# Expert weight addressing on the tensor engine through overlaid SBUF tensors resolved ahead of the matmuls, and a new order of work in the turn of the last expert tile

A Trainium2 kernel in raw Bass, reviewed for correctness before it was run.

## The reference

~~~python
import numpy as np
import jax
import jax.numpy as jnp
def _softmax(x, axis=-1):
    return jax.nn.softmax(x, axis=axis)
def _gelu(x):
    return jax.nn.gelu(x, approximate=True)
def _silu(x):
    return jax.nn.silu(x)
def _sigmoid(x):
    return jax.nn.sigmoid(x)
def _layernorm(x, axis=-1, eps=1e-05):
    m = jnp.mean(x, axis=axis, keepdims=True)
    v = jnp.var(x, axis=axis, keepdims=True)
    return (x - m) / jnp.sqrt(v + eps)
def _scatter_add(tgt, idx, src, axis=0):
    return tgt.at[idx].add(src)
def _segment_sum(src, seg, n):
    return jax.ops.segment_sum(src, seg, n)
kernel_name = 'mk_xattn_ffn_d1_seqx_r4_112bde'
def setup_inputs(seed: int=0):
    np.random.seed(seed)
    _w = jnp.asarray
    def _rec_inputs():
        import jax
        import jax.numpy as jnp
        _rk = jax.random.key(seed)
        x = -0.0005207 + 1.001 * jax.random.normal(jax.random.fold_in(_rk, 1), (32, 128, 256), jnp.float32)
        _lenS = 128 - jax.random.randint(jax.random.fold_in(_rk, 7), (32,), 0, max(1, 128 // 4) + 1, jnp.int32)
        _lenS2 = 128 - jax.random.randint(jax.random.fold_in(_rk, 8), (32,), 0, max(1, 128 // 4) + 1, jnp.int32)
        _ctx_1024P = jax.random.normal(jax.random.fold_in(_rk, 11), (32, 16, 256), jnp.float32)
        _ctx_1024c = jax.random.dirichlet(jax.random.fold_in(_rk, 511), 0.3 * jnp.ones((16,), jnp.float32), (32, 128))
        _ctx_1024t = jnp.einsum('bsk,bkd->bsd', _ctx_1024c, _ctx_1024P)
        _ctx_1024t = _ctx_1024t * jax.lax.rsqrt(jnp.mean(jnp.square(_ctx_1024t)) + 1e-12) * 0.953939
        ctx_1024 = -0.000514642 + 1.00011 * (_ctx_1024t + 0.3 * jax.random.normal(jax.random.fold_in(_rk, 611), (32, 128, 256), jnp.float32))
        return (x, ctx_1024)
    x, ctx_1024 = _rec_inputs()
    def _L0_xattn_setup():
        import jax, jax.numpy as jnp
        import numpy as np
        B, S, E, NH = (1, 512, 256, 8)
        DH = E // NH
        EPS = 1e-06
        LN_EPS = 1e-05
        key = jax.random.key(seed)
        ks = jax.random.split(key, 8)
        q = jax.random.normal(ks[0], (B, S, E), dtype=jnp.float32)
        k = jax.random.normal(ks[1], (B, S, E), dtype=jnp.float32)
        v = jax.random.normal(ks[2], (B, S, E), dtype=jnp.float32)
        scale = 1.0 / np.sqrt(3 * E)
        igate_w = jax.random.normal(ks[3], (NH, 3 * E), dtype=jnp.float32) * scale
        igate_b = jax.random.normal(ks[4], (NH,), dtype=jnp.float32) * 0.1
        fgate_w = jax.random.normal(ks[5], (NH, 3 * E), dtype=jnp.float32) * scale
        fgate_b = jnp.linspace(3.0, 6.0, NH, dtype=jnp.float32)
        out_w = 1.0 + 0.1 * jax.random.normal(ks[6], (E,), dtype=jnp.float32)
        return {'q': q, 'k': k, 'v': v, 'igate_w': igate_w, 'igate_b': igate_b, 'fgate_w': fgate_w, 'fgate_b': fgate_b, 'out_w': out_w}
    _L0_xattn_all = _L0_xattn_setup()
    _L0_xattn_in = {k: v for k, v in _L0_xattn_all.items() if k in ('igate_w', 'igate_b', 'fgate_w', 'fgate_b', 'out_w')}
    del _L0_xattn_all
    def _L0_ffn_setup():
        import jax, jax.numpy as jnp
        import numpy as np
        TOP_K = 2
        key = jax.random.key(seed)
        ks = jax.random.split(key, 6)
        B, S, D, F, E = (2, 512, 256, 1024, 8)
        sd = 1.0 / np.sqrt(D)
        sf = 1.0 / np.sqrt(F)
        return {'x': jax.random.normal(ks[0], (B, S, D), jnp.float32), 'gate_w': jax.random.normal(ks[1], (D, E), jnp.float32) * sd, 'w1': jax.random.normal(ks[2], (E, D, F), jnp.float32) * sd, 'b1': jax.random.normal(ks[3], (E, F), jnp.float32) * 0.01, 'w2': jax.random.normal(ks[4], (E, F, D), jnp.float32) * sf, 'b2': jax.random.normal(ks[5], (E, D), jnp.float32) * 0.01}
    _L0_ffn_all = _L0_ffn_setup()
    _L0_ffn_in = {k: v for k, v in _L0_ffn_all.items() if k in ('gate_w', 'w1', 'b1', 'w2', 'b2')}
    del _L0_ffn_all
    return {'x': x, 'ctx_1024': ctx_1024, 'L0_xattn_igate_w': _L0_xattn_in['igate_w'], 'L0_xattn_igate_b': _L0_xattn_in['igate_b'], 'L0_xattn_fgate_w': _L0_xattn_in['fgate_w'], 'L0_xattn_fgate_b': _L0_xattn_in['fgate_b'], 'L0_xattn_out_w': _L0_xattn_in['out_w'], 'L0_ffn_gate_w': _L0_ffn_in['gate_w'], 'L0_ffn_w1': _L0_ffn_in['w1'], 'L0_ffn_b1': _L0_ffn_in['b1'], 'L0_ffn_w2': _L0_ffn_in['w2'], 'L0_ffn_b2': _L0_ffn_in['b2']}
def reference(x, ctx_1024, L0_xattn_igate_w, L0_xattn_igate_b, L0_xattn_fgate_w, L0_xattn_fgate_b, L0_xattn_out_w, L0_ffn_gate_w, L0_ffn_w1, L0_ffn_b1, L0_ffn_w2, L0_ffn_b2):
    import jax
    import jax.numpy as jnp
    def _L0_xattn_ref(q, k, v, igate_w, igate_b, fgate_w, fgate_b, out_w):
        import jax, jax.numpy as jnp
        import numpy as np
        B, S, E, NH = (1, 512, 256, 8)
        DH = E // NH
        EPS = 1e-06
        LN_EPS = 1e-05
        Bq, Sq, Eq = q.shape
        nh = igate_b.shape[0]
        dh = Eq // nh
        gi = jnp.concatenate([q, k, v], axis=-1)
        ig = (gi @ igate_w.T + igate_b).transpose(0, 2, 1)
        fg = (gi @ fgate_w.T + fgate_b).transpose(0, 2, 1)
        qh = q.reshape(Bq, Sq, nh, dh).transpose(0, 2, 1, 3)
        kh = k.reshape(Bq, Sq, nh, dh).transpose(0, 2, 1, 3)
        vh = v.reshape(Bq, Sq, nh, dh).transpose(0, 2, 1, 3)
        log_f = jax.nn.log_sigmoid(fg)
        cs = jnp.cumsum(log_f, axis=-1)
        diff = cs[..., :, None] - cs[..., None, :]
        mask = jnp.tril(jnp.ones((Sq, Sq), dtype=bool))
        log_fg_mat = jnp.where(mask, diff, -jnp.inf)
        log_D = log_fg_mat + ig[..., None, :]
        max_log_D = jnp.max(log_D, axis=-1, keepdims=True)
        D = jnp.exp(log_D - max_log_D)
        qk = jnp.einsum('bhsd,bhtd->bhst', qh, kh) / jnp.sqrt(jnp.float32(dh))
        C = qk * D
        normalizer = jnp.maximum(jnp.abs(C.sum(-1, keepdims=True)), jnp.exp(-max_log_D))
        h = jnp.einsum('bhst,bhtd->bhsd', C / (normalizer + EPS), vh)
        mean = h.mean(-1, keepdims=True)
        var = ((h - mean) ** 2).mean(-1, keepdims=True)
        hn = (h - mean) / jnp.sqrt(var + LN_EPS)
        hn = hn * out_w.reshape(nh, dh)[None, :, None, :]
        return hn.transpose(0, 2, 1, 3).reshape(Bq, Sq, Eq)
    def _L0_ffn_ref(x, gate_w, w1, b1, w2, b2):
        import jax, jax.numpy as jnp
        import numpy as np
        TOP_K = 2
        B, S, D = x.shape
        T = B * S
        xf = x.reshape(T, D)
        gate_scores = jax.nn.softmax(xf @ gate_w, axis=-1)
        topk_scores, topk_idx = jax.lax.top_k(gate_scores, TOP_K)
        topk_scores = topk_scores / jnp.sum(topk_scores, axis=-1, keepdims=True)
        h = jax.nn.gelu(jnp.einsum('td,edf->etf', xf, w1) + b1[:, None, :], approximate=False)
        y = jnp.einsum('etf,efd->etd', h, w2) + b2[:, None, :]
        tok = jnp.arange(T)
        y_sel = y[topk_idx.T, tok[None, :]]
        out = jnp.einsum('kt,ktd->td', topk_scores.T, y_sel)
        return out.reshape(B, S, D)
    x = x + _L0_xattn_ref(_layernorm(x, axis=-1), ctx_1024, ctx_1024, L0_xattn_igate_w, L0_xattn_igate_b, L0_xattn_fgate_w, L0_xattn_fgate_b, L0_xattn_out_w)
    x = x + _L0_ffn_ref(_layernorm(x, axis=-1), L0_ffn_gate_w, L0_ffn_w1, L0_ffn_b1, L0_ffn_w2, L0_ffn_b2)
    return x
_drawn_inputs = setup_inputs
def setup_inputs(seed=0):
    import zlib
    import numpy as np
    out = dict(_drawn_inputs(seed))
    spreads = {}
    factors = {'L0_xattn_igate_b': 64.0, 'L0_ffn_b1': 8.0, 'L0_ffn_b2': 8.0}
    for name, (base, spread) in spreads.items():
        noise = np.random.default_rng([zlib.crc32(name.encode()), seed]).standard_normal(out[name].shape)
        drawn = base * np.exp(spread * noise) if base else spread * noise
        out[name] = jnp.asarray(drawn.astype(out[name].dtype))
    for name, factor in factors.items():
        out[name] = (out[name] * factor).astype(out[name].dtype)
    return out
~~~

## The kernel before

This version passed the check below.

Parts that the change does not touch are left out, as marked.

~~~python
from contextlib import ExitStack
import concourse.bass as bass
from concourse import mybir
ALU = mybir.AluOpType
ACT = mybir.ActivationFunctionType
AX = mybir.AxisListType.X
F32 = mybir.dt.float32
F16 = mybir.dt.float16
BF16 = mybir.dt.bfloat16
I32 = mybir.dt.int32
P = 128
R = 2 * P
EPS = 1e-6
LN_EPS = 1e-5
BIG = 1e30
HUGE = 1e20
W_SCALE = 64.0
class Chain:
    def __init__(self, sem, per_step):
        self.sem, self.per_step, self.base, self.n = sem, per_step, 0, 0
    def begin(self, step, n=0):
        self.base, self.n = step * self.per_step, n
# ... lines 23 to 30 left out
    def end(self, n=None):
        assert self.n == (self.per_step if n is None else n), (self.n, self.per_step)
def build(nc, x, ctx_in, igate_w, igate_b, fgate_w, fgate_b, out_w, gate_w, w1, b1, w2, b2, out):
    NB, S, D = x.shape
    NH = igate_b.shape[0]
    DH = D // NH
    HG = P // DH
    KC = D // P
    NE, _, F = w1.shape
    FC = F // P
    SB = 4
    NSTEP = NB // SB
    T = NB * S
    G = SB * NH
    QK_SCALE = float(DH) ** -0.5
    assert S == P and D == KC * P and NH == KC * HG and NSTEP % 2 == 0
    NT = (2 * T + NE * (R - 1)) // R
    NBIG = 2 * T // R
    NV = 2 * NE
    REGION = T + R
    PAD_ROW = NE * REGION
    TABLE = PAD_ROW + R
    ROW = D + P // 8
    F_TOK, F_REV, F_LESS, F_SECOND = D, D + 1, D + 2, D + 3
    LOOP_TURNS = (NBIG - 3) // 4
    EARLY = 13
    EARLY_STEPS = 5
    LATE = NT - EARLY
    LATE_BIG = NBIG - EARLY
    assert NT == NBIG + NE - 1 and R == 2 * P and NE % 2 == 0
    LOOP_FIRST = EARLY // 4
    assert EARLY_STEPS * SB * S * 2 // R - (NE - 1) >= EARLY and EARLY == 4 * LOOP_FIRST + 1
    HALVES = ((0, 0), (0, 1), (1, 0))
    DVE_NEXT, DVE_GATES, DVE_HERE, DVE_LAST, ACT_NEXT, ACT_HERE, ACT_LAST = 11, 2, 8, 8, 1, 1, 1
    DVE_CHOOSE, DVE_RECORDS = 9, 7
    DVE_SPLIT = 3
    xs_dram = x.rearrange("(g j) s d -> g s j d", j=SB)
    ctx_dram = ctx_in.rearrange("(g j) s d -> g s j d", j=SB)
    out_dram = out.rearrange("(g j) s d -> g s j d", j=SB)
    out_rows = out.rearrange("b s d -> (b s) d")
    table = nc.dram_tensor("expert_rows", (TABLE, ROW), F32, kind="Internal").ap()
    w1_dram = w1.rearrange("e (k p) f -> (e k) p f", p=P)
    w2_dram = w2.rearrange("e (h c p) d -> (e h) p c d", h=2, p=P)
    NPIECE = NE * 4
    PW = 1024
    assert NPIECE == NB and F == PW and FC * D == 2 * PW
    with ExitStack() as ctx:
        def sb(name, shape, dt=F32):
            return ctx.enter_context(nc.sbuf_tensor(name, shape, dt))
        def sem(name):
            return ctx.enter_context(nc.semaphore(name))
        w1s = sb("w1_halves", [P, NE, 2, KC, F], F16)
        w2s = sb("w2_halves", [P, NE, 2, FC, D], F16)
        xbuf = sb("x_slots", [P, 2, SB, D])
        xin = xbuf[:, 0, :, :]
        xres = xbuf[:, 1, :, :]
        ctxb = sb("ctx_slots", [P, SB, D])
        xfn = sb("xf_rows", [P, 2, SB, ROW])
        vaug = sb("v_centred_and_one", [P, 2, SB, NH, DH + 1])
        qkT = sb("q_and_k_halves", [P, 2, SB, 2, 2 * KC, P], F16)
        E = sb("decay_slots", [P, SB, NH, P])
        Hs = sb("h_slots", [P, SB, NH, DH + 1])
        work = sb("work", [P, SB, D])
        stage = sb("weight_stage", [P, 2, PW])
        ident = sb("ident", [P, P])
        tri = sb("tri", [P, P])
        tri_s = sb("tri_strict", [P, P], BF16)
        ones = sb("ones", [P, P], BF16)
        low = sb("low", [3 * G, 1])
        ident_h = sb("ident_bf16", [P, P], BF16)
        minus_h = sb("minus_ident_f16", [P, P], F16)
        never = sb("minus_big_above", [P, P], BF16)
        meanw = sb("minus_mean_of_head", [P, P], F16)
        pick = sb("pick_head", [3 * G, G], BF16)
        unpick = sb("minus_pick_head", [3 * G, G], BF16)
        runs = sb("a_and_running_max", [3 * G, 2, P])
        parts = sb("three_parts", [3 * G, 2, 2, P], BF16)
        outw = sb("out_w_rows", [P, D])
        gbias = sb("gate_bias_rows", [P, 2, NH])
        wraw = E[0:2 * NH, 0, :, :].rearrange("p a c -> p (a c)")[:, 0:3 * D]
        wgr = E[:, 2, 0, 0:6 * KC * NH].rearrange("p (c o) -> p c o", c=3 * KC)
        graw = E[:, 3, 0, 0:2 * NH].rearrange("p (a h) -> p a h", a=2)
        b1raw = E[0:NE * FC, 1, 0, :]
        gwr = E[:, 3, 1, 0:KC * NE].rearrange("p (k e) -> p k e", k=KC)
        wg = sb("gate_w_halves", [P, 2, 2 * KC, 2 * NH], F16)
        gw = sb("router_w_halves", [P, 2, KC, NE], F16)
        b1T = sb("b1_turned", [P, NE, FC])
        revidx = sb("rev_index", [P, SB, NE])
        ebase = sb("expert_base", [P, NE])
        h_flat = sb("routing_work", [P, 3 * SB * NE])
# ... lines 121 to 126 left out
        def listed(n):
            list_at[0] += n
            return ctxb[:, :, :].rearrange("p j d -> p (j d)")[:, list_at[0] - n:list_at[0]]
        rowi, exi, lim, rev = (listed(NT) for n in range(4))
        rowi, exi = rowi.bitcast(I32), exi.bitcast(I32)
# ... lines 132 to 136 left out
        over = listed(1)
        xT = sb("xf_halves_turned", [P, 2, SB, KC, P], F16)
        b2r = qkT[:, 0, :, :, :, :].rearrange("p j w c t -> p (j w c t)").bitcast(F32).rearrange(
            "p (e d) -> p e d", e=NE)
# ... lines 141 to 190 left out
        ps_s = ctx.enter_context(nc.psum_tensor("scores", [P, HG, 512], F32))
        ps_h = ctx.enter_context(nc.psum_tensor("pv", [P, 512], F32))
        ps_m = ctx.enter_context(nc.psum_tensor("gate_bank", [P, 512], F32))
        ps_x = ctx.enter_context(nc.psum_tensor("route_bank", [P, 512], F32))
        ps_t = ctx.enter_context(nc.psum_tensor("turn_bank", [P, 512], F32))
# ... lines 196 to 288 left out
        SCATTERED = SB * 16
        def number(step):
            return step[0] * 2 + step[1]
        def some(step, n):
            return not (isinstance(step[0], int) and number(step) < n)
        def run_steps(body, eng):
            steps = [None] * 3 + [divmod(g, 2) for g in range(NSTEP)] + [None] * 3
# ... lines 296 to 298 left out
        NEXT_LAST, LAST = divmod(NSTEP - 2, 2), divmod(NSTEP - 1, 2)
        SLOTS_FULL = [(EARLY_STEPS + 1 - n) // 2 for n in range(2)]
        SLOT = (R // P) * ROW
        x_slots = [stage[:, :, :].rearrange("p a f -> p (a f)")[:, s * SLOT:(s + 1) * SLOT] for s in range(3)]
        xg = [x.rearrange("p (b w) -> p b w", w=ROW) for x in x_slots + [v_old[:, 0:SLOT]]]
        hf = E[:, 0:2, :, :].rearrange("p a c t -> p (a c t)")
        hh = [x.rearrange("p (w c t) -> p w c t", w=2, c=FC) for x in (
            E[:, 2:4, :, :].rearrange("p a c t -> p (a c t)").bitcast(F16),
            qkT[:, 1, :, :, :, :].rearrange("p j w c t -> p (j w c t)"))]
        xh = xin.rearrange("p j d -> p (j d)").bitcast(F16).rearrange("p (a w c t) -> p a w c t", a=2, w=2, c=KC)
        v_last = vaug[:, 1, :, :, :].rearrange("p j h e -> p (j h e)")
        yo = [v_last[:, b * 2 * D:(b + 1) * 2 * D].rearrange("p (b d) -> p b d", d=D) for b in range(2)]
# ... lines 311 to 313 left out
        FQ = FC // 4
# ... lines 315 to 330 left out
        class Turn:
            def __init__(self, i, u):
                self.i, self.u = i, u
                self.t = u if isinstance(i, int) and i == 0 else i * 4 + u
            def rows(self, ahead):
                return P if isinstance(self.t, int) and self.t + ahead >= NBIG else R
            def slot(self, ahead):
                return (self.u + ahead) % 4
            def landed(self, ahead, dmas=1):
                return (self.i + ((self.u + ahead) // 4 + 1)) * (16 * dmas)
        def late_turns(eng, turn):
            with eng.Fori(LOOP_FIRST, LOOP_TURNS) as i:
# ... lines 343 to 346 left out
        with nc.Block() as block:
            @block.sync
            def _(sp):
# ... lines 350 to 437 left out
                def load(tr, ahead):
                    k = tr.slot(ahead)
                    row = sp.value_load(rowi[0:1, bass.ds(tr.t + ahead, 1)], min_val=0, max_val=PAD_ROW)
                    sp.dma_start(xg[k], table[bass.ds(row, R), :].rearrange("(b p) w -> p b w", p=P)).then_inc(
                        s_gx[k], 16)
                def next_rows(t):
# ... lines 444 to 446 left out
                    load(tr, 4)
                def turn(tr, first, left):
                    if left > 4:
                        sp.wait_ge(s_xT, tr.t + 1)
                        sp.wait_ge(s_id, tr.t + 1)
# ... lines 452 to 474 left out
                for e in range(NE):
                    clear(bass.ds(sp.value_load(ends[0:1, e:e + 1], min_val=e * REGION, max_val=e * REGION + T), R))
                sp.wait_ge(s_tl2, 2)
                for p in range(2):
# ... lines 479 to 486 left out
            def _(pool):
# ... lines 488 to 564 left out
                def add_rows(tr):
# ... lines 566 to 574 left out
                    pool.sem_inc(s_af, 1)
                def turn(tr, first, left):
                    add_rows(tr)
                pool.wait_ge(s_pv, (NSTEP - 1) * SB)
# ... lines 579 to 591 left out
            def _(act):
# ... lines 593 to 908 left out
                run_steps(body, act)
                def gelu(tr, expert, q, first):
                    if not first:
                        act.wait_ge(s_hh, tr.t * 4 + (q - 3))
# ... lines 913 to 918 left out
                    ins.then_inc(s_ge, 1)
                def turn(tr, first, left):
                    if not left > 0:
                        return
# ... lines 923 to 960 left out
                expert = act.value_load(exi[0:1, 4:5], min_val=0, max_val=NE - 1)
                gelu(Turn(0, 4), expert, 0, False)
                xf_turned(last, 0)
                gelu(Turn(0, 4), expert, 1, False)
                xf_low(last, 0)
                gelu(Turn(0, 4), expert, 2, False)
                xf_turned(last, 1)
                gelu(Turn(0, 4), expert, 3, False)
                xf_low(last, 1)
                turn(Turn(0, 5), False, NT)
# ... lines 971 to 978 left out
            def _(pe):
# ... lines 980 to 982 left out
                def turn(step, j):
# ... lines 984 to 991 left out
                    for c in range(KC):
                        pe.matmul(ps_s[:, j, c * P:(c + 1) * P], xin[:, j, c * P:(c + 1) * P], ident[:, :],
                                  is_transpose=True, start=(c == 0), stop=False)
                    for c in range(KC):
                        ins = pe.matmul(ps_s[:, j, (KC + c) * P:(KC + c + 1) * P], ctxb[:, j, c * P:(c + 1) * P],
                                        ident[:, :], is_transpose=True, start=False, stop=(c == KC - 1))
                    ins.then_inc(s_tq, 1)
                def q_left(step, j):
                    pe.wait_ge(s_te, number(step) * SB + j + 1)
                    pe.matmul(ps_s[:, j, :], minus_h[:, :], qkT[:, step[1], j, 0, :, :].rearrange("p c t -> p (c t)"),
                              start=False, stop=True, skip_group_check=True).then_inc(s_qs, 1)
                def xf_left(step, r):
                    pe.wait_ge(s_xe, number(step) * (SB // 2) + r + 1)
                    pe.matmul(ps_x[:, :], minus_h[:, :], xT[:, 0, 2 * r:2 * r + 2, :, :].rearrange("p j c t -> p (j c t)"),
                              start=False, stop=True, skip_group_check=True).then_inc(s_xs, 1)
                def decay_args(step, j, r):
                    g = number(step)
                    if j == 0 and r == 0:
                        pe.wait_ge(s_sp, g + 1)
                    if j + r or some(step, 1):
                        pe.wait_ge(s_ee, g * (2 * SB) + (2 * j + r))
                    first = j * NH + r * HG
                    pe.matmul(ps_t[:, :], parts[:, step[1], 0, :],
                              pick[:, first:first + HG].unsqueeze(2).broadcast_to([3 * G, HG, P]),
                              start=True, stop=False)
                    for u in range(HG):
                        pe.matmul(ps_t[:, u * P:(u + 1) * P],
                                  unpick[:, first + u:first + u + 1].broadcast_to([3 * G, P]),
                                  parts[:, step[1], 1, :], start=False, stop=False)
                    pe.matmul(ps_t[:, :], ident_h[:, :], never[:, :].unsqueeze(1).broadcast_to([P, HG, P]),
                              start=False, stop=True).then_inc(s_ar, 1)
                def gates(step):
                    g = number(step)
                    if some(step, 1):
                        pe.wait_ge(s_mld, g)
                    else:
                        pe.wait_ge(s_cd, 1)
                    pe.wait_ge(s_ql, g * SB + SB)
# ... lines 1030 to 1036 left out
                def log_f_sum(step):
                    g = number(step)
                    pe.wait_ge(s_ls, g + 1)
                    pe.matmul(ps_cs, tri[:, :], lsg[:, :, :].rearrange("p j h -> p (j h)"),
                              start=True, stop=True).then_inc(s_cs, 1)
                def turn_a(step):
                    g = number(step)
# ... lines 1044 to 1050 left out
                def scores(step, j):
                    g = number(step)
                    if j == 0:
                        turned = 1 if isinstance(g, int) and g == NSTEP - 1 else 2
                        pe.wait_ge(s_ql, g * SB + turned * SB)
                    if j or some(step, 1):
# ... lines 1057 to 1064 left out
                def stream(n):
                    for _ in range(n):
                        pe.matmul(ps_h[:, :], ident_h[:, :], never[:, :].unsqueeze(1).broadcast_to([P, SB, P]),
                                  start=True, stop=True)
                def stream_between(step, n):
                    g = number(step)
# ... lines 1071 to 1073 left out
                def bank_free(step, j):
# ... lines 1075 to 1077 left out
                    if j == 0:
                        centred = 1 if g == NSTEP - 1 else 2
                        pe.wait_ge(s_vc, (g + centred) * 2)
                def stream_before(step, j, n):
                    bank_free(step, j)
                    stream(n)
                def centre(step, r):
# ... lines 1085 to 1092 left out
                    for n in range(2):
                        j = 2 * r + n
                        pe.matmul(ps_h[:, n * D:n * D + D], ident[:, :], ctxb[:, j, :], start=True, stop=False)
                        for c in range(KC):
                            for a in range(2):
# ... lines 1098 to 1100 left out
                def times_v(step, j):
# ... lines 1102 to 1104 left out
                    for u in range(KC):
                        for k in range(HG):
                            h = u * HG + k
                            if k % 2 == 0:
                                pe.matmul(ps_h[:, P + P + 16:512], ident_h[:, :],
                                          never[:, 0:120].unsqueeze(1).broadcast_to([P, 2, 120]), start=True, stop=True)
                            ins = pe.matmul(ps_h[:, h * (DH + 1):(h + 1) * (DH + 1)], E[:, j, k * KC + u, :],
                                            vaug[:, step[1], j, h, :], start=True, stop=True)
                    ins.then_inc(s_pv, 1)
                def turn_xf(step, r):
# ... lines 1115 to 1118 left out
                    elif some(step, 1):
                        pe.wait_ge(s_rec, g)
                    else:
                        pe.wait_ge(s_cd, 1)
                    for j in range(2):
                        for c in range(KC):
                            ins = pe.matmul(ps_x[:, (j * KC + c) * P:(j * KC + c + 1) * P],
                                            xfn[:, step[1], 2 * r + j, c * P:(c + 1) * P], ident[:, :],
                                            is_transpose=True, start=(j == 0 and c == 0), stop=(j == 1 and c == KC - 1))
                    ins.then_inc(s_xt, 1)
                def logits(step):
# ... lines 1130 to 1152 left out
                def turn_weights():
                    pe.wait_ge(s_const, 16 * (2 * HG + 5))
                    for c in range(3 * KC):
                        ins = pe.transpose(ps_x[:, 16 * c:16 * c + 16], wraw[:, c * P:(c + 1) * P],
                                           ident[0:2 * NH, 0:2 * NH])
                    ins = pe.transpose(ps_x[:, 256:256 + NE * FC], b1raw, ident[0:NE * FC, 0:NE * FC])
                    ins.then_inc(s_wt, 1)
                def body(last, step, nxt, after):
# ... lines 1161 to 1316 left out
                    turn(S3, 2)
                    decay_args(S2, 0, 0)
                    turn_max(S2)
                    q_left(S3, 0)
                    turn(S3, 3)
                    q_left(S3, 1)
                    decay_args(S2, 0, 1)
                    turn_xf(S0, 1)
                    q_left(S3, 2)
                    centre(S3, 0)
                    q_left(S3, 3)
                    xf_left(S0, 1)
                    decay_args(S2, 1, 0)
                    scores(S2, 0)
                    logits(S0)
                    decay_args(S2, 1, 1)
                    gates(S3)
                    scores(S2, 1)
                    decay_args(S2, 2, 0)
                    centre(S3, 1)
                    ranks(S0)
                    decay_args(S2, 2, 1)
                    times_v(S2, 0)
                    decay_args(S2, 3, 0)
                    scores(S2, 2)
                    times_v(S2, 1)
                    decay_args(S2, 3, 1)
                first_steps()
                run_steps(body, pe)
                def turn_rows(tr, ahead):
                    pe.wait_ge(s_gx[tr.slot(ahead)], tr.landed(ahead))
                    for c in range(KC):
                        for b in range(tr.rows(ahead) // P):
                            ins = pe.transpose(ps_xt[:, c * R + b * P:c * R + b * P + P],
                                               xg[tr.slot(ahead)][:, b, c * P:(c + 1) * P], ident[:, :])
                    ins.then_inc(s_xT, 1)
                def layer1(tr, expert, first, quarters=range(4)):
                    for f in range(quarters[0] * FQ, (quarters[-1] + 1) * FQ):
                        if f % FQ == 0 and not first:
                            pe.wait_ge(s_ge, tr.t * 4 + (f // FQ - 3))
                        o = ps_s[:, f // FQ, (f % FQ) * R:(f % FQ) * R + tr.rows(0)]
                        n = 0
                        for a, parts in ((0, (0, 1)), (1, (0,))):
                            for k in range(KC):
                                w = w1s[:, bass.ds(expert, 1), a, k, f * P:(f + 1) * P].rearrange("p a f -> p (a f)")
                                for b in parts:
                                    ins = pe.matmul(o, w, xh[:, tr.slot(0) % 2, b, k, 0:tr.rows(0)], start=(n == 0),
                                                    stop=(n == 3 * KC - 1))
                                    n += 1
                        if f % FQ == FQ - 1:
                            ins.then_inc(s_l1, 1)
                def layer2(tr, expert, quarters=range(4)):
                    k = tr.slot(-1)
                    for f in range(quarters[0] * FQ, (quarters[-1] + 1) * FQ):
                        if f % FQ == 0:
                            pe.wait_ge(s_hh, tr.t * 4 + (f // FQ - 3))
                        for n, (a, b) in enumerate(HALVES):
                            w = w2s[:, bass.ds(expert, 1), b, f, :].rearrange("p a d -> p (a d)")
                            for c in range(tr.rows(-1) // P):
                                ins = pe.matmul(ps_y[k % 2][:, c * D:(c + 1) * D],
                                                hh[k % 2][:, a, f, c * P:(c + 1) * P], w,
                                                start=(f == 0 and n == 0 and c == 0),
                                                stop=(f == FC - 1 and n == 2 and c == tr.rows(-1) // P - 1))
                    if quarters[-1] == 3:
                        ins.then_inc(s_l2, 1)
                def expert_of(t):
                    return pe.value_load(exi[0:1, bass.ds(t, 1)], min_val=0, max_val=NE - 1)
                def tile_turn(tr, first, left, beside=()):
                    beside = iter(tuple(beside) + (None,) * 8)
                    def routing():
                        op = next(beside)
                        if op is not None:
                            op[0](*op[1:])
                    if not first:
                        previous = expert_of(tr.t - 1)
                    if left > 0:
                        expert = expert_of(tr.t)
                        pe.wait_ge(s_xh, tr.t + 1)
                        if left > 1:
                            turn_rows(tr, 1)
                        for q in range(4):
                            layer1(tr, expert, first, (q,))
                            routing()
                    if not first:
                        pe.wait_ge(s_y, tr.t * 2 + (Y0 - 4))
                        for q in range(4):
                            layer2(tr, previous, (q,))
                            routing()
                pe.sem_inc(s_l2, L20)
                sixth, last = NEXT_LAST, LAST
                scores(last, 3)
                stream_before(last, 2, 3)
                times_v(last, 2)
                pe.wait_ge(s_tl, 2)
                pe.wait_ge(s_ee, NSTEP * (2 * SB))
                turn_rows(Turn(0, 0), 0)
                stream_before(last, 3, 3)
                times_v(last, 3)
                tile_turn(Turn(0, 0), True, NT, ((turn_xf, sixth, 0), (xf_left, sixth, 0), (turn_xf, sixth, 1)))
                pe.wait_ge(s_hev, NSTEP * SB)
                pe.wait_ge(s_mld, NSTEP)
                tile_turn(Turn(0, 1), False, NT, ((xf_left, sixth, 1), (logits, sixth)))
                tile_turn(Turn(0, 2), False, NT, (None, (ranks, sixth)))
                tile_turn(Turn(0, 3), False, NT)
                tile_turn(Turn(0, 4), False, NT, ((turn_xf, last, 0), (xf_left, last, 0), (turn_xf, last, 1),
                                                  (xf_left, last, 1), (logits, last)))
                tile_turn(Turn(0, 5), False, NT, (None, None, (ranks, last)))
                for n in range(6, EARLY):
                    tile_turn(Turn(0, n), False, NT)
                pe.wait_ge(s_tl2, 2)
                late_turns(pe, tile_turn)
            @block.vector
            def _(dve):
                dve.wait_ge(s_cp, 21)
                def refine(c, var, y, t):
                    c.link(dve, dve.tensor_tensor(t, y, y, ALU.mult))
                    c.link(dve, dve.scalar_tensor_tensor(out=t, in0=t, scalar=-0.5, in1=var, op0=ALU.mult, op1=ALU.mult))
                    c.link(dve, dve.scalar_tensor_tensor(out=y, in0=t, scalar=1.5, in1=y, op0=ALU.add, op1=ALU.mult))
                def stats(c, src, parts, mean_var, var_eps, ready):
                    for j in range(SB):
                        c.inc(dve.bn_stats(parts[:, j, :], src[:, j, :]))
                    c.wait(dve)
                    dve.sem_inc(s_held, 1)
                    for j in range(SB):
                        c.inc(dve.bn_aggr(mean_var[:, j, :], parts[:, j, :]))
# ... lines 1442 to 1494 left out
                def split(step):
# ... lines 1496 to 1502 left out
                    c.link(dve, dve.tensor_copy(to, runs[:, :, :]))
                    left = runs[0:2 * G, :, :]
                    c.link(dve, dve.tensor_tensor(left, left, to[0:2 * G, :, :], ALU.subtract))
                    c.link(dve, dve.tensor_copy(to[0:2 * G, :, :], left))
                    rest = to[G:2 * G, :, :]
                    dve.tensor_tensor(rest, runs[G:2 * G, :, :], rest, ALU.subtract).then_inc(s_sp, 1)
# ... lines 1509 to 1518 left out
                def weights_low(step, n):
# ... lines 1520 to 1522 left out
                    if half == 0:
                        hi, lo = (w1s[:, bass.ds(e, 1), a, k, :].rearrange("p a f -> p (a f)") for a in range(2))
                    else:
                        hi, lo = (w2s[:, bass.ds(e, 1), a, k * (FC // 2):(k + 1) * (FC // 2), :].rearrange("p a c d -> p (a c d)")
                                  for a in range(2))
                    dve.scalar_tensor_tensor(out=lo, in0=stage[:, half, :], scalar=W_SCALE, in1=hi, op0=ALU.mult,
# ... lines 1529 to 1586 left out
                def wide(ap):
                    return ap.unsqueeze(2).broadcast_to([P, SB, NE])
                def choose(step):
                    g, c = number(step), c_cho
# ... lines 1591 to 1594 left out
                    c.link(dve, dve.scalar_tensor_tensor(out=key[:, :, :], in0=dl[:, :, :], scalar=0.0,
                                                         in1=revidx[:, :, :], op0=ALU.is_equal, op1=ALU.mult))
                    first = xfn[:, step[1], :, F_REV]
                    c.link(dve, dve.tensor_reduce(first, key[:, :, :], AX, ALU.max))
                    c.link(dve, dve.tensor_tensor(chosen[:, 0, :, :], key[:, :, :], wide(first), ALU.is_equal))
                    c.link(dve, dve.scalar_tensor_tensor(out=dl2[:, :, :], in0=chosen[:, 0, :, :], scalar=-BIG,
                                                         in1=dl[:, :, :], op0=ALU.mult, op1=ALU.add))
# ... lines 1602 to 1662 left out
                def constants():
# ... lines 1664 to 1666 left out
                    for a in range(2):
                        c_cd.inc(dve.tensor_copy(gbias[:, a, :].rearrange("p (k u) -> p k u", u=KC),
                                                 graw[:, a, :].rearrange("p (u k) -> p k u", u=KC)))
                    c_cd.inc(dve.tensor_copy(b1T[:, :, :], ps_x[:, 256:256 + NE * FC].rearrange("p (e c) -> p e c", e=NE)))
                    c_cd.inc(dve.tensor_copy(revidx[:, :, :], it_rev[:, :, :]))
                    c_cd.inc(dve.tensor_copy(ebase[:, :], it_base[:, :]))
# ... lines 1673 to 1865 left out
                def row_fields(tr, ahead):
                    k = tr.slot(ahead)
                    dve.wait_ge(s_gx[k], tr.landed(ahead))
                    dve.wait_ge(s_af, tr.t + (ahead + FREE0 - 3))
                    one = [a[:, bass.ds(tr.t + ahead, 1)] for a in (rev, lim)]
                    dve.scalar_tensor_tensor(out=part[:, k, :], in0=xg[k][:, :, F_REV], scalar=one[0],
                                             in1=xg[k][:, :, F_LESS], op0=ALU.is_equal, op1=ALU.mult).then_inc(s_gp, 1)
                    dve.scalar_tensor_tensor(out=ids[:, k, :], in0=past[:, :], scalar=one[1],
                                             in1=xg[k][:, :, F_TOK].bitcast(I32), op0=ALU.subtract,
                                             op1=ALU.max).then_inc(s_gp, 1)
                    dve.wait_ge(s_gp, tr.t * 2 + (ahead + 1) * 2)
                    dve.tensor_tensor(gate[:, k, :], xg[k][:, :, F_SECOND], part[:, k, :], ALU.subtract).then_inc(s_id, 1)
                def split_rows(tr, ahead):
                    dve.wait_ge(s_xT, tr.t + (ahead + 1))
                    n = tr.rows(ahead)
                    src = ps_xt[:, :].rearrange("p (c t) -> p c t", c=KC)[:, :, 0:n]
                    hi, lo = (xh[:, tr.slot(ahead) % 2, w, :, 0:n] for w in range(2))
                    dve.tensor_copy(hi, src).then_inc(s_xhi, 1)
                    dve.wait_ge(s_xhi, tr.t + (ahead + 1))
                    dve.tensor_tensor(lo, src, hi, ALU.subtract).then_inc(s_xh, 1)
                def split_gelu(tr, q):
                    dve.wait_ge(s_ge, tr.t * 4 + (q + 1))
                    src = hf[:, q * FQ * R:(q + 1) * FQ * R].rearrange("p (c t) -> p c t", c=FQ)
                    src = src[:, :, 0:tr.rows(0)]
                    hi, lo = (hh[tr.slot(0) % 2][:, a, q * FQ:(q + 1) * FQ, 0:tr.rows(0)] for a in range(2))
                    dve.tensor_copy(hi, src).then_inc(s_hhi, 1)
                    dve.wait_ge(s_hhi, tr.t * 4 + (q + 1))
                    dve.tensor_tensor(lo, src, hi, ALU.subtract).then_inc(s_hh, 1)
                def gate_rows(tr, expert):
                    k = tr.slot(-1)
                    dve.wait_ge(s_l2, tr.t + L20)
                    for b in range(tr.rows(-1) // P):
                        dve.scalar_tensor_tensor(
                            out=yo[k][:, b, :], in0=ps_y[k % 2][:, b * D:(b + 1) * D], scalar=1.0 / W_SCALE,
                            in1=b2r[:, bass.ds(expert, 1), :].rearrange("p a d -> p (a d)"), op0=ALU.mult,
                            op1=ALU.add).then_inc(s_yb, 1)
                    for b in range(tr.rows(-1) // P):
                        dve.wait_ge(s_yb, tr.t * 2 + (b - 1))
                        dve.tensor_scalar(yo[k][:, b, :], yo[k][:, b, :], gate[:, k, b:b + 1], None,
                                          ALU.mult).then_inc(s_y, 1)
                    if tr.rows(-1) < R:
                        dve.sem_inc(s_yb, 1)
                        dve.wait_ge(s_y, tr.t * 2 + (Y0 - 1))
                        dve.sem_inc(s_y, 1)
                def turn(tr, first, left, beside=()):
                    if first:
                        row_fields(tr, 0)
                        split_rows(tr, 0)
                    else:
                        expert = dve.value_load(exi[0:1, bass.ds(tr.t - 1, 1)], min_val=0, max_val=NE - 1)
                    if left > 1:
                        if not first:
                            dve.wait_ge(s_l1, tr.t * 4)
                        split_rows(tr, 1)
                        row_fields(tr, 1)
                    for routing in beside:
                        routing[0](*routing[1:])
                    if left > 0:
                        if not first:
                            dve.wait_ge(s_l2, tr.t + (L20 - 1))
                        for q in range(4):
                            split_gelu(tr, q)
                    if not first:
                        gate_rows(tr, expert)
                def start_of(t):
                    return dve.value_load(exi[0:1, bass.ds(t, 1)], min_val=0, max_val=NE - 1)
                dve.sem_inc(s_y, Y0)
                sixth, last = NEXT_LAST, LAST
                x1_norm(sixth)
                c_of(last, 3)
                row_fields(Turn(0, 0), 0)
                split_rows(Turn(0, 0), 0)
                h_norm(last)
                split_rows(Turn(0, 0), 1)
                row_fields(Turn(0, 0), 1)
                h_scaled(last)
                h_weighted(last)
                x1_of(last)
                for q in range(4):
                    split_gelu(Turn(0, 0), q)
                dve.wait_ge(s_b2, 16)
                turn(Turn(0, 1), False, NT, ((choose, sixth), (x1_stats, last)))
                turn(Turn(0, 2), False, NT, ((records, sixth), (x1_norm, last)))
                turn(Turn(0, 3), False, NT)
                turn(Turn(0, 4), False, NT)
                choose(last)
                turn(Turn(0, 5), False, NT)
                records(last)
                turn(Turn(0, 6), False, NT)
                late_list0()
                turn(Turn(0, 7), False, NT)
                late_list1()
                turn(Turn(0, 8), False, NT)
                late_list2()
                for n in range(9, EARLY - 1):
                    turn(Turn(0, n), False, NT)
                dve.wait_ge(s_tl2, 2)
                turn(Turn(0, EARLY - 1), False, NT)
                late_turns(dve, turn)
_INS = ["x", "ctx_1024", "L0_xattn_igate_w", "L0_xattn_igate_b", "L0_xattn_fgate_w", "L0_xattn_fgate_b",
        "L0_xattn_out_w", "L0_ffn_gate_w", "L0_ffn_w1", "L0_ffn_b1", "L0_ffn_w2", "L0_ffn_b2"]
def kernel(**inputs):
# ... lines 1968 to 1972 left out
    for name in _INS:
        a = np.ascontiguousarray(inputs[name])
        arrays[f"in_{name}"] = a
        args.append(nc.dram_tensor(f"in_{name}", a.shape, mybir.dt.from_np(a.dtype), kind="ExternalInput").ap())
    shape = arrays["in_x"].shape
    args.append(nc.dram_tensor("out_rows", shape, F32, kind="ExternalOutput").ap())
    build(nc, *args)
    r = run_bass_kernel_spmd(nc, [arrays], core_ids=[0])
    return r.results[0]["out_rows"]
~~~

## The change

The tensor engine should not spend time on address arithmetic between matmuls. Each weight piece gets its own SBUF tensor laid over `w1_halves` or `w2_halves`, indexed only by `expert * W_STEP`, and `find_w1` / `find_w2` lower those addresses before the engine waits for its data. In the turn of the last tile, the previous tile's second layer moves between the two halves of the first layer. The vector engine gates that tile's rows in the same place, so the tail of the kernel overlaps better.

~~~diff
--- before.py
+++ after.py
@@ -78,10 +78,19 @@
         def sb(name, shape, dt=F32):
             return ctx.enter_context(nc.sbuf_tensor(name, shape, dt))
         def sem(name):
             return ctx.enter_context(nc.semaphore(name))
+        w1_home = -(-nc.sbuf_base // 32) * 32
         w1s = sb("w1_halves", [P, NE, 2, KC, F], F16)
+        w2_home = -(-nc.sbuf_base // 32) * 32
         w2s = sb("w2_halves", [P, NE, 2, FC, D], F16)
+        W_STEP = 2 * KC * F
+        assert W_STEP == 2 * FC * D and w1_home % 32 == 0 and w2_home == w1_home + NE * W_STEP * 2
+        def same_piece(name, home, first, width):
+            return nc.alloc_sbuf_tensor_at(name, [P, (NE - 1) * W_STEP + width], F16, offset=home + first * 2)
+        w1_piece = [[[same_piece(f"w1_of_{a}{k}{f}", w1_home, (a * KC + k) * F + f * P, P) for f in range(FC)]
+                     for k in range(KC)] for a in range(2)]
+        w2_piece = [[same_piece(f"w2_of_{b}{f}", w2_home, (b * FC + f) * D, D) for f in range(FC)] for b in range(2)]
         xbuf = sb("x_slots", [P, 2, SB, D])
         xin = xbuf[:, 0, :, :]
         xres = xbuf[:, 1, :, :]
         ctxb = sb("ctx_slots", [P, SB, D])
@@ -1349,17 +1358,30 @@
                         for b in range(tr.rows(ahead) // P):
                             ins = pe.transpose(ps_xt[:, c * R + b * P:c * R + b * P + P],
                                                xg[tr.slot(ahead)][:, b, c * P:(c + 1) * P], ident[:, :])
                     ins.then_inc(s_xT, 1)
+                def w1_of(expert, a, k, f):
+                    return w1_piece[a][k][f][:, bass.ds(expert * W_STEP, P)]
+                def w2_of(expert, b, f):
+                    return w2_piece[b][f][:, bass.ds(expert * W_STEP, D)]
+                def find_w1(expert):
+                    for f in range(FC):
+                        for a in range(2):
+                            for k in range(KC):
+                                pe.lower_ap(w1_of(expert, a, k, f), for_matmul_weights=True)
+                def find_w2(expert):
+                    for f in range(FC):
+                        for b in range(2):
+                            pe.lower_ap(w2_of(expert, b, f))
                 def layer1(tr, expert, first, quarters=range(4)):
                     for f in range(quarters[0] * FQ, (quarters[-1] + 1) * FQ):
                         if f % FQ == 0 and not first:
                             pe.wait_ge(s_ge, tr.t * 4 + (f // FQ - 3))
                         o = ps_s[:, f // FQ, (f % FQ) * R:(f % FQ) * R + tr.rows(0)]
                         n = 0
                         for a, parts in ((0, (0, 1)), (1, (0,))):
                             for k in range(KC):
-                                w = w1s[:, bass.ds(expert, 1), a, k, f * P:(f + 1) * P].rearrange("p a f -> p (a f)")
+                                w = w1_of(expert, a, k, f)
                                 for b in parts:
                                     ins = pe.matmul(o, w, xh[:, tr.slot(0) % 2, b, k, 0:tr.rows(0)], start=(n == 0),
                                                     stop=(n == 3 * KC - 1))
                                     n += 1
@@ -1370,9 +1392,9 @@
                     for f in range(quarters[0] * FQ, (quarters[-1] + 1) * FQ):
                         if f % FQ == 0:
                             pe.wait_ge(s_hh, tr.t * 4 + (f // FQ - 3))
                         for n, (a, b) in enumerate(HALVES):
-                            w = w2s[:, bass.ds(expert, 1), b, f, :].rearrange("p a d -> p (a d)")
+                            w = w2_of(expert, b, f)
                             for c in range(tr.rows(-1) // P):
                                 ins = pe.matmul(ps_y[k % 2][:, c * D:(c + 1) * D],
                                                 hh[k % 2][:, a, f, c * P:(c + 1) * P], w,
                                                 start=(f == 0 and n == 0 and c == 0),
@@ -1382,27 +1404,33 @@
                 def expert_of(t):
                     return pe.value_load(exi[0:1, bass.ds(t, 1)], min_val=0, max_val=NE - 1)
                 def tile_turn(tr, first, left, beside=()):
                     beside = iter(tuple(beside) + (None,) * 8)
+                    before_last = isinstance(tr.t, int) and left == 1
                     def routing():
                         op = next(beside)
                         if op is not None:
                             op[0](*op[1:])
                     if not first:
                         previous = expert_of(tr.t - 1)
                     if left > 0:
                         expert = expert_of(tr.t)
+                        find_w1(expert)
                         pe.wait_ge(s_xh, tr.t + 1)
                         if left > 1:
                             turn_rows(tr, 1)
-                        for q in range(4):
+                        for q in range(2 if before_last else 4):
                             layer1(tr, expert, first, (q,))
                             routing()
                     if not first:
+                        find_w2(previous)
                         pe.wait_ge(s_y, tr.t * 2 + (Y0 - 4))
                         for q in range(4):
                             layer2(tr, previous, (q,))
                             routing()
+                    if before_last:
+                        for q in range(2, 4):
+                            layer1(tr, expert, first, (q,))
                 pe.sem_inc(s_l2, L20)
                 sixth, last = NEXT_LAST, LAST
                 scores(last, 3)
                 stream_before(last, 2, 3)
@@ -1907,8 +1935,9 @@
                         dve.sem_inc(s_yb, 1)
                         dve.wait_ge(s_y, tr.t * 2 + (Y0 - 1))
                         dve.sem_inc(s_y, 1)
                 def turn(tr, first, left, beside=()):
+                    before_last = isinstance(tr.t, int) and left == 1
                     if first:
                         row_fields(tr, 0)
                         split_rows(tr, 0)
                     else:
@@ -1922,12 +1951,15 @@
                         routing[0](*routing[1:])
                     if left > 0:
                         if not first:
                             dve.wait_ge(s_l2, tr.t + (L20 - 1))
-                        for q in range(4):
+                        for q in range(2 if before_last else 4):
                             split_gelu(tr, q)
                     if not first:
                         gate_rows(tr, expert)
+                    if before_last:
+                        for q in range(2, 4):
+                            split_gelu(tr, q)
                 def start_of(t):
                     return dve.value_load(exi[0:1, bass.ds(t, 1)], min_val=0, max_val=NE - 1)
                 dve.sem_inc(s_y, Y0)
                 sixth, last = NEXT_LAST, LAST
~~~

## The check

The check is the build for the chip, then a run in the instruction-level simulator with its race detector on. The run must end, and the outputs must be finite and agree with the reference within bounds. The ways it can end:

A. it passes
B. a data race: two accesses to the same memory (SBUF, PSUM or DRAM) that nothing orders, a PSUM bank conflict among them
C. a semaphore race: a wait that different increments can meet, or an increment or clear that is not ordered with a wait and can change what the wait sees
D. deadlock or hang: instructions wait on each other for ever, whether the build finds the cycle, the simulator stops, or the run times out
E. NaN or inf turns up in an output or on the way
F. wrong values: finite, but they differ from the reference by more than the check allows
G. a read of memory that was never written or still holds another tile's data, or an access out of bounds
H. the build refuses the kernel: no space, an operand or instruction that the hardware rules do not allow, or a check of the builder such as low-precision accumulation
I. the chip stops the program with an error

## The review, before the run

**Overlay geometry.** `w1s` is `[P, NE, 2, KC, F]` with NE=8, KC=2, F=1024, so one expert takes 4096 elements. `W_STEP = 2*KC*F` = 4096, and `2*FC*D` = 2·8·256 = 4096 as asserted.
- A w1 piece starts at `(a*KC + k)*F + f*P`, the flat offset of `w1s[:, 0, a, k, f*P]`.
- A w2 piece starts at `(b*FC + f)*D`, which matches `w2s[:, 0, b, f, :]`.
- The largest w1 start is 3968, and 3968 + 7·4096 + 128 = 32768, exactly the end of `w1s`. For w2, 3840 + 28672 + 256 = 32768.
- The greatest index, 7·4096 plus the width, equals the piece's declared width, so the bounds hold for `max_val=NE - 1`.
- Starts are 32-byte aligned plus multiples of 256 bytes, well within the element-alignment rule on the Trainium skill's "SBUF" page.

**Where the overlays sit.** `w1_home` assumes that `sb(...)` allocates at `sbuf_base` rounded up to 32. `w2_home == w1_home + NE*W_STEP*2` would fail at build if the allocator ran the other way. The overlays end no later than the real tensors, so they do not overrun `xbuf`.

**Weight ordering.** ACT and DVE still write `w1s` and `w2s`, and the PE reads the same bytes through another handle. No wait ahead of the matmuls was removed. `find_*` only lowers addresses and reads no weights, and `expert_of` stays where it was.

**Registers.** `find_w1` touches 32 pieces and `find_w2` 16. `find_w2` comes after layer 1, so about 32 addresses are live at once. In the special turn, 16 remaining w1 addresses and 16 w2 addresses give a similar peak. If `lower_ap` shares one offset, the need is smaller. A limit here, or an argument such as `for_matmul_weights=True` being refused, would stop the build. This place deserves the least trust, since the builder's limits are not visible. The roles are right: w1 is the stationary operand and w2 the moving one.

**Which turn changes.** NT=39 and NBIG=32. The loop covers turns 13–28 and the rest are static. `left > 1` means a next tile exists, so `left == 1` is turn 38. The `isinstance` test excludes loop turns. PE and DVE use the same condition.

**Counts at turn 38.**
- PE layer 1 q0 and q1 wait for `s_ge` 149 and 150, set by tile 37's gelu.
- `layer2(37)` waits for `s_hh` 149–152. All four come from DVE turn 37, which keeps the old order.
- Its `s_y` wait is Y0+72, met by gating through turn 36.
- Layer 1 q2 and q3 then wait for `s_ge` 151 and 152, already due.
- DVE splits q0 and q1 on `s_ge` 153 and 154, then `gate_rows` waits for `s_l2` = L20+38. PE reaches that without needing anything from DVE turn 38. DVE then waits for 155 and 156, which follow PE's q2 and q3 through ACT. There is no cycle.
- Turn 39's `layer2(38)` waits for `s_hh` 153–156, all produced.
- `s_l1`, `s_hh` and `s_l2` keep one producer each, the same totals and the same order within each semaphore.

**Buffers at turn 38.**
- `hh`: tile 38 uses slot 0 and tile 37 slot 1. The wait on `s_l2` L20+37 protects slot 0 from tile 36's reader.
- `hf`: ACT still waits for `s_hh` before overwriting each quarter.
- `xh`: no further `split_rows` runs at turn 38 or 39, so late layer 1 quarters read intact rows.
- `ps_s`: each quarter keeps its own bank, freed by `s_ge`. `ps_y` alternates and its reuse stays behind `s_y`.
- `yo`, `gate`, `ids`: `row_fields` still precedes `gate_rows`, and the `s_af` wait is unchanged.
- `s_yb`: the one-block case waits for 75, and turns 1–37 give 74 plus this turn's one.

**Numerics.** Accumulation order within each output is unchanged, so values should not move.

Chances: A 72%, B 3%, C 2%, D 4%, E 1%, F 3%, G 3%, H 11%, I 1%.

Forecast: A

## The result

The version read memory that it had not written, or went out of bounds.

~~~text
RuntimeError: Attempt to read data for sbuf tensor w1_of_000_49 (id: 8) accessed memory that's potentially conflicting with
  - w1_halves (line 79, 
~~~

## The repair

A later version passed the same check. Against the failing version:

~~~diff
--- before.py
+++ after.py
@@ -73,29 +73,20 @@
     w2_dram = w2.rearrange("e (h c p) d -> (e h) p c d", h=2, p=P)
     NPIECE = NE * 4
     PW = 1024
     assert NPIECE == NB and F == PW and FC * D == 2 * PW
     with ExitStack() as ctx:
         def sb(name, shape, dt=F32):
             return ctx.enter_context(nc.sbuf_tensor(name, shape, dt))
         def sem(name):
             return ctx.enter_context(nc.semaphore(name))
-        w1_home = -(-nc.sbuf_base // 32) * 32
         w1s = sb("w1_halves", [P, NE, 2, KC, F], F16)
-        w2_home = -(-nc.sbuf_base // 32) * 32
         w2s = sb("w2_halves", [P, NE, 2, FC, D], F16)
-        W_STEP = 2 * KC * F
-        assert W_STEP == 2 * FC * D and w1_home % 32 == 0 and w2_home == w1_home + NE * W_STEP * 2
-        def same_piece(name, home, first, width):
-            return nc.alloc_sbuf_tensor_at(name, [P, (NE - 1) * W_STEP + width], F16, offset=home + first * 2)
-        w1_piece = [[[same_piece(f"w1_of_{a}{k}{f}", w1_home, (a * KC + k) * F + f * P, P) for f in range(FC)]
-                     for k in range(KC)] for a in range(2)]
-        w2_piece = [[same_piece(f"w2_of_{b}{f}", w2_home, (b * FC + f) * D, D) for f in range(FC)] for b in range(2)]
         xbuf = sb("x_slots", [P, 2, SB, D])
         xin = xbuf[:, 0, :, :]
         xres = xbuf[:, 1, :, :]
         ctxb = sb("ctx_slots", [P, SB, D])
         xfn = sb("xf_rows", [P, 2, SB, ROW])
         vaug = sb("v_centred_and_one", [P, 2, SB, NH, DH + 1])
         qkT = sb("q_and_k_halves", [P, 2, SB, 2, 2 * KC, P], F16)
         E = sb("decay_slots", [P, SB, NH, P])
         Hs = sb("h_slots", [P, SB, NH, DH + 1])
@@ -1354,23 +1345,23 @@
                 run_steps(body, pe)
                 def turn_rows(tr, ahead):
                     pe.wait_ge(s_gx[tr.slot(ahead)], tr.landed(ahead))
                     for c in range(KC):
                         for b in range(tr.rows(ahead) // P):
                             ins = pe.transpose(ps_xt[:, c * R + b * P:c * R + b * P + P],
                                                xg[tr.slot(ahead)][:, b, c * P:(c + 1) * P], ident[:, :])
                     ins.then_inc(s_xT, 1)
                 def w1_of(expert, a, k, f):
-                    return w1_piece[a][k][f][:, bass.ds(expert * W_STEP, P)]
+                    return w1s[:, bass.ds(expert, 1), a, k, f * P:(f + 1) * P].rearrange("p a f -> p (a f)")
                 def w2_of(expert, b, f):
-                    return w2_piece[b][f][:, bass.ds(expert * W_STEP, D)]
-                def find_w1(expert):
-                    for f in range(FC):
+                    return w2s[:, bass.ds(expert, 1), b, f, :].rearrange("p a d -> p (a d)")
+                def find_w1(expert, half):
+                    for f in range(half * FC // 2, (half + 1) * FC // 2):
                         for a in range(2):
                             for k in range(KC):
                                 pe.lower_ap(w1_of(expert, a, k, f), for_matmul_weights=True)
                 def find_w2(expert):
                     for f in range(FC):
                         for b in range(2):
                             pe.lower_ap(w2_of(expert, b, f))
                 def layer1(tr, expert, first, quarters=range(4)):
                     for f in range(quarters[0] * FQ, (quarters[-1] + 1) * FQ):
@@ -1408,32 +1399,35 @@
                     before_last = isinstance(tr.t, int) and left == 1
                     def routing():
                         op = next(beside)
                         if op is not None:
                             op[0](*op[1:])
                     if not first:
                         previous = expert_of(tr.t - 1)
                     if left > 0:
                         expert = expert_of(tr.t)
-                        find_w1(expert)
+                        find_w1(expert, 0)
                         pe.wait_ge(s_xh, tr.t + 1)
                         if left > 1:
                             turn_rows(tr, 1)
                         for q in range(2 if before_last else 4):
+                            if q == 2:
+                                find_w1(expert, 1)
                             layer1(tr, expert, first, (q,))
                             routing()
                     if not first:
                         find_w2(previous)
                         pe.wait_ge(s_y, tr.t * 2 + (Y0 - 4))
                         for q in range(4):
                             layer2(tr, previous, (q,))
                             routing()
                     if before_last:
+                        find_w1(expert, 1)
                         for q in range(2, 4):
                             layer1(tr, expert, first, (q,))
                 pe.sem_inc(s_l2, L20)
                 sixth, last = NEXT_LAST, LAST
                 scores(last, 3)
                 stream_before(last, 2, 3)
                 times_v(last, 2)
                 pe.wait_ge(s_tl, 2)
                 pe.wait_ge(s_ee, NSTEP * (2 * SB))
~~~

## Which parts matter

Each of these was run through the same check:

- the repair without its part at lines 82 to 92 (from `w1_home = -(-nc.sbuf_base // 32) * 32`) of the failing version: passed the check
- the repair without its part at lines 1422 to 1422 (from `layer1(tr, expert, first, (q,))`) of the failing version: passed the check
- the repair without its part at lines 1431 to 1431 (from `for q in range(2, 4):`) of the failing version: passed the check

## Why

**The fault.** The expert weights have two sets of SBUF tensors over the same bytes, written through one set and read through the other. `w1s = sb("w1_halves", ...)` allocates the memory. `same_piece` then places 48 more tensors over the two weight blocks with `nc.alloc_sbuf_tensor_at(name, ..., offset=home + first * 2)`: 32 for w1 and 16 for w2.

The writers kept the owner's name. `weights_low` takes `hi, lo = (w1s[:, bass.ds(e, 1), a, k, :] ...)`. The reader changed name: `w1_of` returned `w1_piece[a][k][f][:, bass.ds(expert * W_STEP, P)]`, which `layer1` hands to `pe.matmul`. No printed line writes through a `w1_of_...` tensor.

**How the message arises.** `w1_of_000` is the piece with a=0, k=0, f=0. It starts at `w1_home` and spans 7·4096 + 128 = 28800 elements, or 57600 of the 65536 bytes per partition of `w1_halves`. In the printed code its data is first read by the first `layer1` of `tile_turn(Turn(0, 0), True, ...)`. The simulator found those bytes tied to `w1_halves` and refused the read: "accessed memory that's potentially conflicting with", followed by `w1_halves (line 79,`. The part of the message shown does not name the instruction, so the matmul is inferred from code order.

The offset arithmetic is not the fault. No piece runs past the end of its block, the last of each set ends exactly there, and each piece's start equals the flat index of the slice it replaces.

**What the repair does.** The lines that matter are the two returns:
- `w1_of` goes back to `w1s[:, bass.ds(expert, 1), a, k, f * P:(f + 1) * P].rearrange("p a f -> p (a f)")`.
- `w2_of` goes back to the same form on `w2s`.

Reader and writer then name the same tensor. This removes the second name that was refused. By the arithmetic the same bytes are read as before, so it corrects no wrong address and adds no ordering.

**What the runs of parts decide.**
- With the block from `w1_home = ...` to `w2_piece = ...` kept, the version passed. The overlaid tensors were still declared, but nothing read through them. Declaring them is harmless here, and so is reading `w1_halves` while other tensors lie over it. What was refused is the read through the overlay.
- Without the added `if q == 2: find_w1(expert, 1)` it passed. Without the `find_w1(expert, 1)` before the late quarters it also passed. Neither has anything to do with this failure.

The `before_last` order on the tensor and vector engines stands unchanged in the repair, so it is not involved.

**Not settled.**
- The two returns alone, with the old undivided `find_w1`, were not run. The evidence points to that as the smallest repair, but does not prove it.
- Why `find_w1` was divided into halves is not shown. No run tests an undivided `find_w1` on `w1s`.
- The `w2_of_...` reads have the same form and would be expected to fail in the same way; not run, since the simulator stopped earlier.
- The message is cut off, so any other tensors in its list, and the exact rule (last writer, or some other record per tensor), are unknown.

## On a chip

Probably only the checker objects: the code's offsets put each piece on the same bytes that `w1s` or `w2s` would give, and the waits before the matmuls are unchanged. The "SBUF" page of the Trainium skill describes an operand as a start address with steps and counts, so a tensor's name is not part of what the engine receives. No chip run is shown.

## The review in hindsight

The step that went wrong is in the paragraph on weight ordering: "ACT and DVE still write `w1s` and `w2s`, and the PE reads the same bytes through another handle. No wait ahead of the matmuls was removed." The first sentence states the fault exactly. The second treats it as a question of time order only. It was assumed, without checking, that the simulator keeps its record of written memory by address alone and would accept data written under one tensor's name and read under another's.

The code gave reason to doubt that. All 48 new tensors come from `alloc_sbuf_tensor_at`, and no printed line writes to any of them, while `w1s` and `w2s` stay allocated for the whole `ExitStack`. The other printed reuse of SBUF takes views of the owning tensor instead: `wraw` and `hf` from `E`, `listed` from `ctxb`, `b2r` from `qkT`. In the printed code the overlay was the one place that left this habit. It deserved the least trust, and G deserved more than 3%.

That mark went to register limits and `for_matmul_weights=True`. The build raised no objection to either in the version that failed.

Nothing shown contradicts the rest. The offset arithmetic agrees with everything shown, and the repair keeps the new order of the last turn unchanged and passes.

## What to carry to other kernels

When a change lays a new SBUF tensor over an existing one, list who writes and who reads under each name. A tensor that is read but never written through its own handle can be refused by the simulator even when every byte and every wait is right. Declaring the overlay proved harmless here, so check the accesses; slices and rearranged views of the owning tensor passed.
